# A change to a kernel

A Trainium2 kernel in raw Bass. Each change is traced through the code before it is run; then its result is given, and at the end why.

## The inputs

From the reference program:

~~~python
kernel_name = 'mk_recurrent_d1_jaxref_r8_281d79'
~~~

The reference program's inputs, by name, type and shape:

~~~text
L0_attn_x: float32 [16, 256, 128]
L0_attn_Wq: float32 [128, 128]
L0_attn_Aq: float32 [128, 8]
L0_attn_Bq: float32 [8, 128]
L0_attn_Wk: float32 [128, 128]
L0_attn_Ak: float32 [128, 8]
L0_attn_Bk: float32 [8, 128]
L0_attn_Wv: float32 [128, 128]
L0_attn_Av: float32 [128, 8]
L0_attn_Bv: float32 [8, 128]
L0_attn_Wp: float32 [128, 128]
L0_ffn_W1: float32 [8, 128, 512]
L0_ffn_b1: float32 [8, 512]
L0_ffn_W2: float32 [8, 512, 128]
L0_ffn_b2: float32 [8, 128]
L0_ffn_Wr: float32 [128, 8]
L0_ffn_br: float32 [8]
~~~

## The kernel

This version passes the check below. Parts that the changes do not touch are left out, as marked.

~~~python
from contextlib import ExitStack
import numpy as np
import concourse.bass as bass
import concourse.mybir as mybir
F32 = mybir.dt.float32
BF16 = mybir.dt.bfloat16
I32 = mybir.dt.int32
U32 = mybir.dt.uint32
ALU = mybir.AluOpType
ACT = mybir.ActivationFunctionType
AX = mybir.AxisListType
P = 128
NB, T, D = 16, 256, 128
NT = NB * T // P
H, DH = 16, 8
NP = H // 2
BLK = 64
NBLK = T // BLK
RANK = 8
LORA_SCALE = 16 / RANK
E, HID = 8, 512
NC_H = HID // P
WE = HID + NC_H * D + NC_H
WB = WE + 2 * NC_H
SLOT_TILES = (NB * T + E * (P - 1)) // P
EPS = 1e-5
LN_GROUPS = (slice(0, NT // 4), slice(NT // 4, NT))
NEG = -1e30
PLACES_Q = (slice(0, 3), slice(3, 6, 2), slice(4, 5))
PLACES_K = (slice(2, 5), slice(0, 6, 5), slice(1, 2))
TERMS = 6
CONST_ROW = 48
MAX_ROW = 54
LOADS = 4
UNITS = ([(3, (p, p + 1)) for p in range(0, NP, 2)] + [(2, (p, p + 1)) for p in range(0, NP, 2)]
         + [(1, tuple(range(p, p + 4))) for p in (0, 4)] + [(0, tuple(range(NP)))])
NU = len(UNITS)
PV_AFTER = {1: (0, 1), 3: (2, 3), 5: (4, 5), 7: (6, 7), 8: (8,), 9: (9,), 10: (10,)}
NPV = len(PV_AFTER)
XT_GROUPS = [(0, 3)] + [(t, t + 4) for t in range(3, SLOT_TILES, 4)]
XS_LOADS = ((0, 1), (1, 3), (3, len(XT_GROUPS)))
TURNS = SLOT_TILES // 3
EXPERTS_AFTER, GATE_STEP, GATE_TILES = 4, 5, 2
GATE_CHUNKS = {GATE_STEP + c: (GATE_TILES * c, GATE_TILES * (c + 1)) for c in range(8)} | {13: (16, 20), 14: (20, 28), 15: (28, 32)}
GATHERED = {i: min(4 * (i - EXPERTS_AFTER + 1), NT) for i in range(EXPERTS_AFTER, NB)}
GATE_PIECES = (5, 7, 9, 10)
GATE_STEPS = list(GATE_CHUNKS)
GATE_OF = {n: c for c, (n0, n1) in enumerate(GATE_CHUNKS.values()) for n in range(n0, n1)}
RESIDUAL_STEP = [max(b + 2, GATE_STEPS[GATE_OF[2 * b + 1]]) for b in range(NB)]
def program(nc, x, w_dense, lora, br, w_experts, const_f32, const_bf16, q_const_rows, k_const_rows, out):
    x_tiles = x.rearrange("b (j p) d -> p (b j) d", p=P)
    out_tiles = out.rearrange("b (j p) d -> p (b j) d", p=P)
    qk_dram = nc.dram_tensor("qk_parts", [NB, 2, TERMS, P, T], BF16).ap()
    xs_dram = nc.dram_tensor("sorted_rows", [SLOT_TILES * P, D], F32).ap()
    y_dram = nc.dram_tensor("expert_rows", [SLOT_TILES * P, D], F32).ap()
    const_bf16, q_const_rows, k_const_rows = (a.bitcast(BF16) for a in (const_bf16, q_const_rows, k_const_rows))
    ctx = ExitStack()
    with ctx:
        def sb(name, shape, dt=F32):
            return ctx.enter_context(nc.sbuf_tensor(name, shape, dt))
        def sem(name):
            return ctx.enter_context(nc.semaphore(name))
        bank = [ctx.enter_context(nc.psum_tensor(f"bank{i}", [P, 512], F32)) for i in range(8)]
# ... lines 64 to 78 left out
        wr_sb = dense[:, 4 * P:4 * P + E]
# ... lines 80 to 93 left out
        xnT_slot = sb("xnT_slot", [P, 2, T])
# ... lines 95 to 99 left out
        logits = sb("logits", [P, NT, E])
# ... lines 101 to 115 left out
        row_max = [sb(f"row_max{r}", [P, NBLK, NP]) for r in range(2)]
        nmax = [sb(f"nmax{r}", [P, NBLK, 3, NP], BF16) for r in range(2)]
        nmax_rem = sb("nmax_rem", [P, NBLK, NP])
# ... lines 119 to 132 left out
        gate_e = [w_slot[r][:, 0:8 * D] for r in range(2)]
        names = """weights_in x_in0 x_in1 x_in2 x_in3 zero_src zeros_out lora_ps w_eff_done experts_in
            crelu c_mm c_row_done c_bc_ps c_bc_done stats_done var_done std_done dve_seq ln_done
            xn_done xn_kept xT_ps xT_done qk_ps v_ps lg_ps part1_done rem_done part2_done part3_done v_done lg_done
            qk_out0 qk_out1 const_rows_in diag_zero vd_zero vd_one onehot_done rank_ps slots_done tile_expert_done scattered
            qd_ks_in0 qd_ks_in1 qs_kd_in0 qs_kd_in1 max_in0 max_in1 s_ps max_done mT_ps nmax1 nmax_r nmax2 nmax3 nmaxT_done
            vdiag_done st_ps exp_done pv_ps oT_done otok_ps rz_done otok_done o2T_ps o2T_done s_out_ps s_done
            w_done xs_in0 xs_in1 xs_in2 xsT_ps xsT_done h_ps bias_done h_done y_ps y_done
            gathered fz fe fd fr fg fs res_done y_out0 y_out1 y_out2 stored""".split()
        S = {n: sem(n) for n in names}
        def wait(eng, name, value):
            if not isinstance(value, int) or value > 0:
                eng.wait_ge(S[name], value)
        def lens(unit):
            n, pairs = UNITS[unit]
            return n, pairs, BLK * (n + 1)
        def attention_steps(body, eng, experts=None):
            body(0, 0, False)
            with eng.Fori(0, EXPERTS_AFTER // 2) as k:
# ... lines 152 to 158 left out
            for i in (13, 14, 15):
                body(i, i % 2, i in GATE_CHUNKS)
        def has(i, low, high):
            return not isinstance(i, int) or low <= i <= high
        def projection_steps(turn, project, eng, between=None):
            turn(0, 0, True)
            turn(1, 1, True)
            project(0, 0, True)
            turn(2, 0, False)
            project(1, 1, True)
            if between:
                between()
            with eng.Fori(1, NB // 2 - 1) as k:
                turn(k * 2 + 1, 1, False)
                project(k * 2, 0, False)
                turn(k * 2 + 2, 0, False)
                project(k * 2 + 1, 1, False)
            turn(NB - 1, 1, False)
            project(NB - 2, 0, False)
            project(NB - 1, 1, False)
        block = ctx.enter_context(nc.Block())
        @block.sync
        def _(sp):
# ... lines 182 to 216 left out
            def load_for_max(b, r):
                load_stack(q_diag[r], True, True, b, f"qd_ks_in{r}")
                load_stack(k_plain[r], False, False, b, f"qd_ks_in{r}")
            def load_for_probs(b, r):
                load_stack(q_plain[r], False, True, b, f"qs_kd_in{r}")
                load_stack(k_diag[r], True, False, b, f"qs_kd_in{r}")
            def load_max_rows(b, r):
                sp.wait_ge(S["nmaxT_done"], b + 1)
                for a in range(2):
                    rows = slice(64 * a + MAX_ROW, 64 * a + MAX_ROW + 3)
                    sp.dma_start(q_plain[r][rows], nmaxT[r][:, a * T:(a + 1) * T]).then_inc(S[f"max_in{r}"], 16)
            def store_batches(k0, k1):
                with sp.Fori(k0, k1) as k:
                    for r in range(2):
                        store_parts(k * 2 + r, r)
# ... lines 232 to 249 left out
            def load_expert(e):
                sp.dma_start(w_all[:, bass.ds(e, 1), 0:WE].rearrange("p o f -> p (o f)"),
                             w_experts[bass.ds(e, 1)].rearrange("o p f -> (o p) f")).then_inc(S["experts_in"], 16)
            def store_out(b0, b1):
                sp.wait_ge(S["res_done"], b1)
                tiles = slice(2 * b0, 2 * b1)
                sp.dma_start(out_tiles[:, tiles, :], s_all[:, tiles, :]).then_inc(S["stored"], 16)
            def step(i, r, gate):
                if has(i, 0, 14):
                    wait(sp, "st_ps", i * NU)
                    load_for_probs(i + 1, 1 - r)
                if has(i, 0, 12):
                    sp.wait_ge(S["s_ps"], (i + 2) * NU)
                    load_for_max(i + 3, 1 - r)
                if has(i, 0, 14):
                    load_max_rows(i + 1, 1 - r)
                if not isinstance(i, int) and not gate:
                    for n in range(2):
                        load_expert(i * 2 + n - 2)
                if isinstance(i, int) and i >= 13:
                    store_out(*{13: (0, 8), 14: (8, 10), 15: (10, 13)}[i])
# ... lines 271 to 279 left out
                def store_y(t, r):
                    sp.wait_ge(S["y_done"], t + 1)
                    sp.dma_start(y_dram[bass.ds(t * P, P), :], y_slot[:, r, :]).then_inc(S[f"y_out{r}"], 16)
# ... lines 283 to 301 left out
            def keep(b, r, first):
                pool.wait_ge(S["xn_done"], 2 * b + 2)
                pool.wait_ge(S["vd_one"], 2)
                pool.tensor_copy(xn_all[:, bass.ds(b * 2, 2), :], xn_slot[:, r]).then_inc(S["xn_kept"], 1)
            def third_part(b, r, first):
                if not first:
                    pool.wait_ge(S[f"qk_out{r}"], (b - r) * 40)
                pool.wait_ge(S["part2_done"], b + 1)
                pool.tensor_tensor(parts[:, r, 2], rem[:, r].rearrange("p (s t) -> p s t", s=2), parts[:, r, 1], ALU.subtract).then_inc(S["part3_done"], 1)
            projection_steps(keep, third_part, pool)
            def spread_v(b, r):
                v = v_all[:, bass.ds(b, 1)].rearrange("p o n h d -> p (o n h) d")
                pool.tensor_tensor(v_halves[r][:, :, :, 0:DH], v.unsqueeze(2).to_broadcast([P, NBLK * NP, 2, DH]),
                                   of_half.unsqueeze(1).unsqueeze(3).to_broadcast([P, NBLK * NP, 2, DH]),
                                   ALU.mult).then_inc(S["vdiag_done"], 1)
            pool.wait_ge(S["v_done"], NB)
            spread_v(0, 0)
            def scatter(tiles):
                for n in tiles:
                    pool.indirect_dma_start(xs_dram[:, :], bass.IndirectOffsetOnAxis(slot_of[:, n:n + 1], axis=0),
                                            xn_all[:, n, :], None).then_inc(S["scattered"], 16)
            def gather(tiles):
                for n in tiles:
                    pool.indirect_dma_start(y_tok[:, n, :], None, y_dram[:, :],
                                            bass.IndirectOffsetOnAxis(slot_of[:, n:n + 1], axis=0)).then_inc(S["gathered"], 16)
            def pre_gate(c):
                n0, n1 = GATE_CHUNKS[GATE_STEPS[c]]
                pool.tensor_tensor(y_tok[:, n0:n1, :], y_tok[:, n0:n1, :],
                                   c_bc[:, :].unsqueeze(1).to_broadcast([P, n1 - n0, D]), ALU.add).then_inc(S["fz"], 1)
            def gate_product(c):
                n0, n1 = GATE_CHUNKS[GATE_STEPS[c]]
                pool.wait_ge(S["fr"], len(GATE_PIECES) * (c + 1))
                pool.tensor_tensor(y_tok[:, n0:n1, :], y_tok[:, n0:n1, :],
                                   gate_e[GATE_STEPS[c] % 2][:, 0:(n1 - n0) * D].rearrange("p (j d) -> p j d", d=D), ALU.mult).then_inc(S["fg"], 1)
            def residual(b):
                tiles = slice(2 * b, 2 * b + 2)
                pool.wait_ge(S["s_done"], b + 1)
                pool.wait_ge(S["fg"], GATE_OF[2 * b + 1] + 1)
                pool.tensor_tensor(s_all[:, tiles, :], s_all[:, tiles, :], y_tok[:, tiles, :], ALU.mult).then_inc(S["fs"], 1)
                pool.wait_ge(S["fs"], b + 1)
                pool.tensor_tensor(s_all[:, tiles, :], s_all[:, tiles, :], x_all[:, tiles, :], ALU.add).then_inc(S["res_done"], 1)
# ... lines 343 to 372 left out
        def _(act):
            def deviation(group):
                g = LN_GROUPS[group]
                act.wait_ge(S["var_done"], group + 1)
                act.activation(ln[:, 4, g], ln[:, 3, g], ACT.Sqrt).then_inc(S["std_done"], 1)
            deviation(0)
            def turn_x(b, r, first):
                act.wait_ge(S["xT_ps"], b + 1)
                if not first:
                    act.wait_ge(S["lg_ps"], b - 1)
                act.activation(xnT_slot[:, r, :], bank[r][:, 0:T], ACT.Copy).then_inc(S["xT_done"], 1)
            def evacuate(b, r, first):
                act.wait_ge(S["qk_ps"], b + 1)
                if not first:
                    act.wait_ge(S[f"qk_out{r}"], (b - r) * 40)
                act.activation(parts[:, r, 0], bank[2 + r][:, :].rearrange("p (s t) -> p s t", s=2), ACT.Copy).then_inc(S["part1_done"], 1)
                act.wait_ge(S["v_ps"], b + 1)
                act.activation(v_all[:, bass.ds(b, 1)].rearrange("p o n h d -> p (o n h d)"),
                               bank[4 + r][:, 0:T], ACT.Copy).then_inc(S["v_done"], 1)
                act.wait_ge(S["rem_done"], b + 1)
                act.activation(parts[:, r, 1], rem[:, r].rearrange("p (s t) -> p s t", s=2), ACT.Copy).then_inc(S["part2_done"], 1)
            projection_steps(turn_x, evacuate, act, lambda: deviation(1))
            def max_rows(b, r):
                act.wait_ge(S["mT_ps"], b + 1)
                if has(b, 2, 15):
                    act.wait_ge(S[f"max_in{r}"], (b - r) * 16)
                act.activation(nmaxT[r][:, :], bank[5][0:3 * NP, :], ACT.Copy).then_inc(S["nmaxT_done"], 1)
            def out_o2T(b):
                act.wait_ge(S["o2T_ps"], b + 1)
                act.activation(o2T[:, :], bank[7][:, 0:2 * P], ACT.Copy).then_inc(S["o2T_done"], 1)
            def out_s(b):
                act.wait_ge(S["s_out_ps"], b + 1)
                act.activation(s_all[:, bass.ds(b * 2, 2), :], bank[7][:, 2 * P:4 * P].rearrange("p (j d) -> p j d", d=D),
                               ACT.Copy).then_inc(S["s_done"], 1)
            max_rows(0, 0)
            def gate_exp(i, r):
                if isinstance(i, int):
                    (n0, n1), c = GATE_CHUNKS[i], GATE_STEPS.index(i)
                    tiles, width = slice(n0, n1), n1 - n0
                else:
                    c = i - GATE_STEP
                    tiles, width = bass.ds(c * GATE_TILES, GATE_TILES), GATE_TILES
                act.wait_ge(S["fz"], c + 1)
                act.wait_ge(S["y_done"], SLOT_TILES)
                act.activation(gate_e[r][:, 0:width * D].rearrange("p (j d) -> p j d", d=D), y_tok[:, tiles, :],
                               ACT.Exp, scale=-1.0).then_inc(S["fe"], 1)
            def step(i, r, gate):
                for u in range(NU):
                    n, pairs, ln_u = lens(u)
                    w = ln_u * len(pairs)
                    act.wait_ge(S["st_ps"], i * NU + u + 1)
                    wait(act, "pv_ps", i * NPV)
                    act.activation(probs[:, u, 0:w], bank[2 + (u + r) % 2][:, 0:w], ACT.Exp).then_inc(S["exp_done"], 1)
                    if has(i, 0, 14) and u == 4:
                        max_rows(i + 1, 1 - r)
                    if has(i, 1, 15):
                        if u == 7:
                            out_o2T(i - 1)
                        if u == 9:
                            out_s(i - 1)
                    if gate and u == 3:
                        gate_exp(i, r)
                act.wait_ge(S["pv_ps"], (i + 1) * NPV)
                wait(act, "otok_ps", i)
                act.activation(oT[:, :], bank[4][:, :], ACT.Copy).then_inc(S["oT_done"], 1)
            def experts():
# ... lines 439 to 442 left out
                def turn_xs(g):
                    t0, t1 = XT_GROUPS[g]
                    act.wait_ge(S["xsT_ps"], g + 1)
                    act.activation(xs_all[:, t0:t1, :], bank[6 + g % 2][:, 0:(t1 - t0) * P].rearrange("p (t d) -> p t d", d=D),
                                   ACT.Copy).then_inc(S["xsT_done"], 1)
                def copy_weights(t, r):
                    e = act.value_load(tile_expert[0:1, bass.ds(t, 1)], min_val=0, max_val=E - 1)
                    wait(act, "y_ps", t - 2)
                    act.activation(w_slot[r], w_all[:, bass.ds(e, 1), :].rearrange("p o f -> p (o f)"), ACT.Copy).then_inc(S["w_done"], 1)
                copy_weights(0, 0)
                turn_xs(0)
# ... lines 454 to 470 left out
        def _(dve):
            seq = [0]
            def then(ins):
                seq[0] += 1
                ins.then_inc(S["dve_seq"], 1)
                dve.wait_ge(S["dve_seq"], seq[0])
            def moments(c):
                dve.wait_ge(S[f"x_in{c}"], 16)
                for n in range(c * NT // 4, (c + 1) * NT // 4):
                    last = dve.bn_stats(stats[:, n, :], x_all[:, n, :])
                then(last)
            def statistics(group):
                g = LN_GROUPS[group]
                mean_e, m2_e, mean_o, m2_o = (stats[:, g, c] for c in (1, 2, 4, 5))
                dve.tensor_tensor(ln[:, 0, g], mean_e, mean_o, ALU.add)
                dve.tensor_tensor(ln[:, 1, g], mean_e, mean_o, ALU.subtract)
                then(dve.tensor_tensor(ln[:, 2, g], m2_e, m2_o, ALU.add))
                then(dve.tensor_tensor(ln[:, 1, g], ln[:, 1, g], ln[:, 1, g], ALU.mult))
                then(dve.tensor_scalar(ln[:, 2, g], ln[:, 2, g], 1.0 / D, EPS, ALU.mult, ALU.add))
                dve.scalar_tensor_tensor(ln[:, 3, g], ln[:, 1, g], 0.25, ln[:, 2, g], ALU.mult, ALU.add).then_inc(S["var_done"], 1)
                dve.wait_ge(S["std_done"], group + 1)
                then(dve.reciprocal(ln[:, 5, g], ln[:, 4, g]))
                then(dve.tensor_tensor(ln[:, 6, g], ln[:, 5, g], ln[:, 5, g], ALU.mult))
                then(dve.tensor_tensor(ln[:, 6, g], ln[:, 6, g], ln[:, 3, g], ALU.mult))
                then(dve.tensor_scalar(ln[:, 6, g], ln[:, 6, g], -0.5, 1.5, ALU.mult, ALU.add))
                then(dve.tensor_tensor(rstd[:, g], ln[:, 5, g], ln[:, 6, g], ALU.mult))
                then(dve.scalar_tensor_tensor(nmr[:, g], ln[:, 0, g], -0.5, rstd[:, g], ALU.mult, ALU.mult))
# ... lines 498 to 503 left out
            then(last)
            dve.tensor_scalar(w_eff[:, 0, :], w_eff[:, 0, :], float(DH) ** -0.5, None, ALU.mult).then_inc(S["w_eff_done"], 1)
            def normalise(b, r, first):
                if not first:
                    dve.wait_ge(S["xT_ps"], b - 1)
                    dve.wait_ge(S["xn_kept"], b - 1)
                for j in range(2):
                    tile = bass.ds(b * 2 + j, 1)
                    dve.tensor_scalar(xn_slot[:, r, j, :], x_all[:, tile, :].rearrange("p o d -> p (o d)"),
                                      rstd[:, tile], nmr[:, tile], ALU.mult, ALU.add).then_inc(S["xn_done"], 1)
            def remainder(b, r, first):
                dve.wait_ge(S["part1_done"], b + 1)
                if not first:
                    dve.wait_ge(S["part3_done"], b - 1)
                dve.tensor_tensor(rem[:, r].rearrange("p (s t) -> p s t", s=2), bank[2 + r][:, :].rearrange("p (s t) -> p s t", s=2),
                                  parts[:, r, 0], ALU.subtract).then_inc(S["rem_done"], 1)
                dve.wait_ge(S["lg_ps"], b + 1)
                dve.tensor_tensor(logits[:, bass.ds(b * 2, 2), :], bank[6 + r][:, 0:2 * E].rearrange("p (j e) -> p j e", e=E),
                                  br_sb[:, :].unsqueeze(1).to_broadcast([P, 2, E]), ALU.add).then_inc(S["lg_done"], 1)
            normalise(0, 0, True)
            normalise(1, 1, True)
            moments(1)
            for b in range(2):
                normalise(b + 2, b, False)
                remainder(b, b, True)
                moments(b + 2)
            statistics(1)
            with dve.Fori(1, NB // 2 - 1) as k:
                for r in range(2):
                    normalise(k * 2 + 2 + r, r, False)
                    remainder(k * 2 + r, r, False)
            for r in range(2):
                remainder(NB - 2 + r, r, False)
            dve.wait_ge(S["lg_done"], NB)
            lg = logits[:, :, :]
            shape = [P, NT, E]
            m3 = [rt[:, c, :].rearrange("p (n e) -> p n e", e=E) for c in range(6)]
            def choose():
                iota3 = iota8.unsqueeze(1).to_broadcast(shape)
                then(dve.tensor_reduce(r32[:, 0, :], lg, AX.X, ALU.max))
                then(dve.tensor_tensor(m3[0], lg, r32[:, 0, :].unsqueeze(2).to_broadcast(shape), ALU.is_equal))
                then(dve.scalar_tensor_tensor(m3[1], m3[0], -float(E), iota3, ALU.mult, ALU.add))
                then(dve.tensor_reduce(r32[:, 1, :], m3[1], AX.X, ALU.min))
                then(dve.tensor_scalar(r32[:, 1, :], r32[:, 1, :], float(E), None, ALU.add))
                then(dve.tensor_tensor(m3[0], iota3, r32[:, 1, :].unsqueeze(2).to_broadcast(shape), ALU.is_equal))
                dve.tensor_copy(onehot_b[:, :, :], m3[0]).then_inc(S["onehot_done"], 1)
            def running_counts():
                dve.wait_ge(S["rank_ps"], 2)
                dve.memset(r32[:, 2, :], 0.0)
                then(dve.tensor_copy(m3[1], bank[7][:, NT * E:2 * NT * E].rearrange("p (n e) -> p n e", e=E)))
                for e in range(E):
                    last = dve.tensor_tensor_scan(m3[2][:, :, e], m3[1][:, :, e], r32[:, 2, :], 0.0, ALU.add, ALU.add)
                then(last)
            def segments():
                then(dve.tensor_scalar(r8[:, 0, :], m3[2][:, NT - 1, :], float(P - 1), None, ALU.add))
                then(dve.tensor_copy(r8i[:, 0, :], r8[:, 0, :]))
                then(dve.tensor_scalar(r8i[:, 1, :], r8i[:, 0, :], P.bit_length() - 1, None, ALU.arith_shift_right))
                then(dve.tensor_copy(r8[:, 1, :], r8i[:, 1, :]))
                then(dve.tensor_tensor_scan(r8[:, 2, :], r8[:, 1, :], r32[:, 2, 0:E], 0.0, ALU.add, ALU.add))
                then(dve.tensor_tensor(r8[:, 3, :], r8[:, 2, :], r8[:, 1, :], ALU.subtract))
                then(dve.tensor_scalar(r8[:, 4, :], r8[:, 3, :], float(P), None, ALU.mult))
            def token_slots():
                then(dve.tensor_tensor(m3[3], m3[2], m3[1], ALU.subtract))
                then(dve.tensor_tensor(m3[4], bank[7][:, 0:NT * E].rearrange("p (n e) -> p n e", e=E), m3[3], ALU.add))
                then(dve.tensor_tensor(m3[5], m3[4], r8[:, 4, :].unsqueeze(1).to_broadcast(shape), ALU.add))
                then(dve.tensor_tensor(m3[4], m3[5], m3[0], ALU.mult))
                then(dve.tensor_reduce(r32[:, 3, :], m3[4], AX.X, ALU.add))
                dve.tensor_copy(slot_of[:, :], r32[:, 3, :]).then_inc(S["slots_done"], 1)
            def tile_experts():
                te_shape = [1, SLOT_TILES, E]
                then(dve.tensor_tensor(te_cmp[:, :, :], iota_tile.unsqueeze(2).to_broadcast(te_shape),
                                       r8[0:1, 2, :].unsqueeze(1).to_broadcast(te_shape), ALU.is_ge))
                then(dve.tensor_reduce(te_f[:, 0, :], te_cmp[:, :, :], AX.X, ALU.add))
                then(dve.tensor_scalar(te_f[:, 1, :], te_f[:, 0, :], float(E - 1), None, ALU.min))
                dve.tensor_copy(tile_expert[:, :], te_f[:, 1, :]).then_inc(S["tile_expert_done"], 1)
            def unit_max(b, r, u):
                n, pairs, ln_u = lens(u)
                dve.wait_ge(S["s_ps"], b * NU + u + 1)
                dve.tensor_reduce(row_max[r][:, n, pairs[0]:pairs[-1] + 1],
                                  bank[(u + r) % 2][:, 0:ln_u * len(pairs)].rearrange("p (c k) -> p c k", k=ln_u),
                                  AX.X, ALU.max).then_inc(S["max_done"], 1)
            def max_parts(b, r):
                dve.wait_ge(S["max_done"], (b + 1) * NU)
                if has(b, 2, 15):
                    dve.wait_ge(S["mT_ps"], b - 1)
                dve.tensor_scalar(nmax[r][:, :, 0, :], row_max[r][:, :, :], -1.0, None, ALU.mult).then_inc(S["nmax1"], 1)
                dve.wait_ge(S["nmax1"], b + 1)
                dve.scalar_tensor_tensor(nmax_rem[:, :, :], row_max[r][:, :, :], -1.0, nmax[r][:, :, 0, :],
                                         ALU.mult, ALU.subtract).then_inc(S["nmax_r"], 1)
                dve.wait_ge(S["nmax_r"], b + 1)
                dve.tensor_copy(nmax[r][:, :, 1, :], nmax_rem[:, :, :]).then_inc(S["nmax2"], 1)
                dve.wait_ge(S["nmax2"], b + 1)
                dve.tensor_tensor(nmax[r][:, :, 2, :], nmax_rem[:, :, :], nmax[r][:, :, 1, :], ALU.subtract).then_inc(S["nmax3"], 1)
            def divide(b):
                dve.wait_ge(S["otok_ps"], b + 1)
                ov = bank[6][:, :].rearrange("p (c k) -> p c k", k=16)
                wait(dve, "o2T_ps", b)
                dve.reciprocal(rz[:, :], ov[:, :, DH]).then_inc(S["rz_done"], 1)
                dve.wait_ge(S["rz_done"], b + 1)
                dve.tensor_tensor(o_tok[:, :, :].rearrange("p j (c d) -> p (j c) d", d=DH), ov[:, :, 0:DH],
                                  rz[:, :].unsqueeze(2).to_broadcast([P, 2 * H, DH]), ALU.mult).then_inc(S["otok_done"], 1)
            choose()
            for b in range(2):
                for u in range(NU):
                    unit_max(b, b, u)
                max_parts(b, b)
            def gate_recip(i, r, u):
                c, n = (GATE_STEPS.index(i), GATE_CHUNKS[i][1] - GATE_CHUNKS[i][0]) if isinstance(i, int) else (i - GATE_STEP, GATE_TILES)
                e = gate_e[r][:, 0:n * D]
                if u == 4:
                    dve.wait_ge(S["fe"], c + 1)
                    dve.tensor_scalar(e, e, 1.0, None, ALU.add).then_inc(S["fd"], 1)
                    dve.wait_ge(S["fd"], c + 1)
                if u in GATE_PIECES:
                    w, q = n * D // len(GATE_PIECES), GATE_PIECES.index(u)
                    piece = e[:, q * w:(q + 1) * w]
                    dve.reciprocal(piece, piece).then_inc(S["fr"], 1)
            ROUTING = {1: running_counts, 4: segments, 7: token_slots, 10: tile_experts}
            def step(i, r, gate):
                for u in range(NU):
                    if has(i, 0, 13):
                        unit_max(i + 2, r, u)
                    if u == 3 and has(i, 1, 15):
                        divide(i - 1)
                    if gate:
                        gate_recip(i, r, u)
                    if isinstance(i, int) and i == 0 and u in ROUTING:
                        ROUTING[u]()
                if has(i, 0, 13):
                    max_parts(i + 2, r)
            def relu(t, r):
                dve.wait_ge(S["h_ps"], t + 1)
                wait(dve, "y_ps", t - 2)
                for c in range(NC_H):
                    last = dve.tensor_scalar(hT[:, r, c, :], bank[r][:, c * P:(c + 1) * P], w_slot[r][:, WE + c:WE + c + 1],
                                             w_slot[r][:, WE + NC_H + c:WE + NC_H + c + 1], ALU.max, ALU.add)
                last.then_inc(S["h_done"], 1)
            def keep_y(t, r, turn):
                dve.wait_ge(S["y_ps"], t + 1)
                if turn is not None:
                    dve.wait_ge(S[f"y_out{r}"], turn * 16)
                dve.tensor_copy(y_slot[:, r, :], bank[3 + r][:, 0:D]).then_inc(S["y_done"], 1)
# ... lines 646 to 669 left out
        def _(pe):
# ... lines 671 to 675 left out
            pe.wait_ge(S["w_eff_done"], 1)
            def turn(b, r, first):
                pe.wait_ge(S["xn_done"], 2 * b + 2)
                if not first:
                    pe.wait_ge(S["xT_done"], b - 1)
                for j in range(2):
                    last = pe.transpose(bank[r][:, j * P:(j + 1) * P], xn_slot[:, r, j, :], ident_f)
                last.then_inc(S["xT_ps"], 1)
            def project(b, r, first):
                pe.wait_ge(S["xT_done"], b + 1)
                if not first:
                    pe.wait_ge(S["rem_done"], b - 1)
                by_block = xnT_slot[:, r, :].rearrange("p (k i) -> p i k", k=NBLK)
                for n in range(2):
                    last = pe.matmul(bank[2 + r][:, n * T:(n + 1) * T], w_eff[:, n, :], by_block, start=(n == 0),
                                     stop=True, skip_group_check=True)
                last.then_inc(S["qk_ps"], 1)
                if not first:
                    pe.wait_ge(S["v_done"], b - 1)
                for n in range(NBLK):
                    for a in range(2):
                        last = pe.matmul(bank[4 + r][64 * a:64 * a + 64, n * BLK:(n + 1) * BLK], xnT_slot[:, r, n * BLK:(n + 1) * BLK],
                                         w_eff[:, 2, 64 * a:64 * a + 64], start=(n == 0), stop=True, skip_group_check=True)
                last.then_inc(S["v_ps"], 1)
                if not first:
                    pe.wait_ge(S["lg_done"], b - 1)
                for j in range(2):
                    last = pe.matmul(bank[6 + r][:, j * E:(j + 1) * E], xnT_slot[:, r, j * P:(j + 1) * P], wr_sb[:, :],
                                     start=(j == 0), stop=True, skip_group_check=True)
                last.then_inc(S["lg_ps"], 1)
            projection_steps(turn, project, pe)
            def count():
                pe.wait_ge(S["onehot_done"], 1)
                oh = onehot_b[:, :, :].rearrange("p n e -> p (n e)")
                pe.matmul(bank[7][:, 0:NT * E], before_b, oh, start=True, stop=True, skip_group_check=True).then_inc(S["rank_ps"], 1)
                pe.matmul(bank[7][:, NT * E:2 * NT * E], ones_b, oh, start=True, stop=True, skip_group_check=True).then_inc(S["rank_ps"], 1)
            def blocks(columns, low, high):
                return columns.rearrange("p (i k) -> p i k", k=NBLK)[:, :, low:high]
            def max_scores(b, r, u):
                n, pairs, ln_u = lens(u)
                if u == 0:
                    pe.wait_ge(S[f"qd_ks_in{r}"], (b - r) * (LOADS * 8) + LOADS * 16)
                wait(pe, "max_done", b * NU + u - 1)
                ps = bank[(u + r) % 2]
                for c, p in enumerate(pairs):
                    pe.matmul(ps[:, c * ln_u:(c + 1) * ln_u], q_diag[r][:, p].rearrange("x h t -> x (h t)")[:, n::NBLK], blocks(k_plain[r][:, p, :], 0, n + 1),
                              start=(c == 0), stop=False, skip_group_check=True)
                pe.matmul(ps[:, 0:ln_u * len(pairs)].rearrange("p (c k) -> p c k", k=ln_u)[:, :, n::n + 1], ident_b,
                          mask_qk.unsqueeze(1).to_broadcast([P, len(pairs), BLK]), start=False, stop=True,
                          skip_group_check=True).then_inc(S["s_ps"], 1)
            def scores(b, r, u):
                n, pairs, ln_u = lens(u)
                kb = NBLK - 1 - n
                if u == 0:
                    pe.wait_ge(S[f"qs_kd_in{r}"], (b - r) * (LOADS * 8) + LOADS * 16)
                    pe.wait_ge(S[f"max_in{r}"], (b - r) * 16 + 32)
                wait(pe, "exp_done", b * NU + u - 1)
                ps = bank[2 + (u + r) % 2]
                for c, p in enumerate(pairs):
                    pe.matmul(ps[:, c * ln_u:(c + 1) * ln_u], k_diag[r][:, p].rearrange("x h t -> x (h t)")[:, kb::NBLK], blocks(q_plain[r][:, p, :], kb, NBLK),
                              start=(c == 0), stop=False, skip_group_check=True)
                pe.matmul(ps[:, 0:ln_u * len(pairs)].rearrange("p (c k) -> p c k", k=ln_u)[:, :, 0::n + 1], ident_b,
                          mask_kq.unsqueeze(1).to_broadcast([P, len(pairs), BLK]), start=False, stop=True,
                          skip_group_check=True).then_inc(S["st_ps"], 1)
            def values(b, r, u):
                if u == 1:
                    pe.wait_ge(S["vdiag_done"], b + 1)
                    wait(pe, "oT_done", b)
                pe.wait_ge(S["exp_done"], b * NU + u + 1)
                for w in PV_AFTER[u]:
                    n, pairs, ln_u = lens(w)
                    kb = NBLK - 1 - n
                    for c, p in enumerate(pairs):
                        j, g = p % 4, p // 4
                        by_block = bank[4][32 * j:32 * j + 32, g * T:(g + 1) * T].rearrange("p (k i) -> p i k", k=NBLK)
                        last = pe.matmul(by_block[:, :, kb:NBLK], v_diag[r][:, kb, p, :],
                                         probs[:, w, c * ln_u:(c + 1) * ln_u], start=(kb == 0 and g == 0), stop=(kb == NBLK - 1),
                                         skip_group_check=True)
                last.then_inc(S["pv_ps"], 1)
            def turn_max(b, r):
                pe.wait_ge(S["nmax3"], b + 1)
                wait(pe, "nmaxT_done", b)
                for n in range(NBLK):
                    last = pe.matmul(bank[5][0:3 * NP, n::NBLK], nmax[r][:, n].rearrange("p c h -> p (c h)"), ident_b, start=(n == 0),
                                     stop=True, skip_group_check=True)
                last.then_inc(S["mT_ps"], 1)
            def turn_o(b):
                pe.wait_ge(S["oT_done"], b + 1)
                wait(pe, "otok_done", b)
                for j in range(2):
                    for g in range(2):
                        last = pe.transpose(bank[6][:, (j * 2 + g) * P:(j * 2 + g + 1) * P], oT[:, g * T + j * P:g * T + (j + 1) * P], ident_f)
                last.then_inc(S["otok_ps"], 1)
            def turn_o_back(b):
                pe.wait_ge(S["otok_done"], b + 1)
                wait(pe, "s_done", b)
                for j in range(2):
                    last = pe.transpose(bank[7][:, j * P:(j + 1) * P], o_tok[:, j, :], ident_f)
                last.then_inc(S["o2T_ps"], 1)
            def out_project(b):
                pe.wait_ge(S["o2T_done"], b + 1)
                for j in range(2):
                    last = pe.matmul(bank[7][:, (2 + j) * P:(3 + j) * P], o2T[:, j * P:(j + 1) * P], wp_sb[:, :],
                                     start=True, stop=True, skip_group_check=True)
                last.then_inc(S["s_out_ps"], 1)
            pe.wait_ge(S["rem_done"], NB)
            pe.wait_ge(S["v_done"], NB)
            pe.wait_ge(S["lg_done"], NB)
            count()
            for u in range(NU):
                max_scores(0, 0, u)
            for u in range(NU):
                max_scores(1, 1, u)
                if u == 1:
                    turn_max(0, 0)
            def step(i, r, gate):
                for u in range(NU):
                    scores(i, r, u)
                    if has(i, 0, 13):
                        max_scores(i + 2, r, u)
                    if u - 1 in PV_AFTER:
                        values(i, r, u - 1)
                    if has(i, 0, 14) and u == 3:
                        turn_max(i + 1, 1 - r)
                    if has(i, 1, 15):
                        if u == 1:
                            turn_o(i - 1)
                        if u == 6:
                            turn_o_back(i - 1)
                        if u == 8:
                            out_project(i - 1)
                values(i, r, NU - 1)
            def experts():
                b = EXPERTS_AFTER
                pe.wait_ge(S["max_done"], (b + 3) * NU)
                pe.wait_ge(S["exp_done"], (b + 1) * NU)
                pe.wait_ge(S["oT_done"], b + 1)
                pe.wait_ge(S["nmaxT_done"], b + 2)
                pe.wait_ge(S["s_done"], b)
                def add_row():
                    pe.wait_ge(S["crelu"], 1)
                    for e in range(E):
                        for c in range(NC_H):
                            pe.matmul(bank[5][0:1, 0:D], rb1[:, e, c:c + 1], w_all[:, e, HID + c * D:HID + (c + 1) * D],
                                      start=(e == 0 and c == 0), stop=False)
                    pe.matmul(bank[5][0:1, 0:D], ones_f[0:E, 0:1], b2_sb, start=False, stop=True).then_inc(S["c_mm"], 1)
                def spread_row():
                    pe.wait_ge(S["c_row_done"], 1)
                    pe.matmul(bank[5][:, D:2 * D], ones_f[0:1, :], c_row[:, :], start=True, stop=True).then_inc(S["c_bc_ps"], 1)
# ... lines 825 to 841 left out
                def output(t, r):
                    pe.wait_ge(S["h_done"], t + 1)
                    wait(pe, "y_done", t - 2)
                    for c in range(NC_H):
                        last = pe.matmul(bank[3 + r][:, 0:D], hT[:, r, c, :], w_slot[r][:, HID + c * D:HID + (c + 1) * D],
                                         start=(c == 0), stop=(c == NC_H - 1))
                    last.then_inc(S["y_ps"], 1)
# ... lines 849 to 872 left out
    def bf16_bits(a):
        u = np.asarray(a, np.float32).view(np.uint32)
        return ((u + 0x7fff + ((u >> 16) & 1)) >> 16).astype(np.uint16)
    def value(bits):
        return (bits.astype(np.uint32) << 16).view(np.float32)
# ... lines 878 to 901 left out
def kernel(L0_attn_x, L0_attn_Wq, L0_attn_Aq, L0_attn_Bq, L0_attn_Wk, L0_attn_Ak, L0_attn_Bk, L0_attn_Wv, L0_attn_Av,
# ... lines 903 to 905 left out
    def pair_order(w):
        w = np.asarray(w)
        return w.reshape(w.shape[0], NP, 2, DH).transpose(0, 2, 3, 1).reshape(w.shape[0], H * DH)
    def halves(w):
        w = np.asarray(w)
        return w.reshape(w.shape[0], NP, 2, DH).transpose(0, 2, 1, 3).reshape(w.shape[0], H * DH)
# ... lines 912 to 926 left out
    args = [nc.dram_tensor(n, a.shape, mybir.dt.from_np(a.dtype), kind="ExternalInput").ap() for n, a in arrays.items()]
    out = nc.dram_tensor("out", (NB, T, D), F32, kind="ExternalOutput").ap()
# ... lines 929 to 932 left out
~~~

## The check

Each version is built for the chip and then run in the instruction-level simulator with its race detector on. The run must end, and the outputs must be finite and agree with the reference within bounds. A version can fail by a data race, a semaphore race, a deadlock, NaN or inf, wrong values, a read of memory that it has not written, or a refusal by the build. The simulator fills memory that was never written with NaN and refuses most reads of bytes that still belong to an earlier tile. The race detector takes semaphore waits and drains, with what follows from them, as order. Queue order serves between TensorE's matmuls and transposes, except in the row-tile case below; on another engine it does not order a compute instruction's write after an earlier compute instruction's read, whatever the distance. It also counts as data races, when nothing orders them, two engines on one PSUM bank and 32-partition quadrant, reads included; two matmuls from different row tiles of one tiling mode into one bank and quadrant; and two Pool instructions in which different Q7 cores both read or both write the same 16 partitions, the cores being counted from each operand's start partition. A wait on an engine's compute instruction covers its earlier compute instructions. Most reads of SBUF or PSUM bytes last written under another tensor's name are refused, padding included.

## Change 1, to the kernel above

~~~diff
--- before.py
+++ after.py
@@ -37,13 +37,15 @@
 NU = len(UNITS)
 PV_AFTER = {1: (0, 1), 3: (2, 3), 5: (4, 5), 7: (6, 7), 8: (8,), 9: (9,), 10: (10,)}
 NPV = len(PV_AFTER)
+BESIDE = NB - 4
+EARLY_UNITS = {BESIDE + n: [(m // NU, m % NU) for m in range(2 * NU * n // 4, 2 * NU * (n + 1) // 4)] for n in range(4)}
 XT_GROUPS = [(0, 3)] + [(t, t + 4) for t in range(3, SLOT_TILES, 4)]
 XS_LOADS = ((0, 1), (1, 3), (3, len(XT_GROUPS)))
 TURNS = SLOT_TILES // 3
 EXPERTS_AFTER, GATE_STEP, GATE_TILES = 4, 5, 2
 GATE_CHUNKS = {GATE_STEP + c: (GATE_TILES * c, GATE_TILES * (c + 1)) for c in range(8)} | {13: (16, 20), 14: (20, 28), 15: (28, 32)}
 GATHERED = {i: min(4 * (i - EXPERTS_AFTER + 1), NT) for i in range(EXPERTS_AFTER, NB)}
-GATE_PIECES = (5, 7, 9, 10)
+GATE_PIECES = (7, 8, 9, 10)
 GATE_STEPS = list(GATE_CHUNKS)
 GATE_OF = {n: c for c, (n0, n1) in enumerate(GATE_CHUNKS.values()) for n in range(n0, n1)}
 RESIDUAL_STEP = [max(b + 2, GATE_STEPS[GATE_OF[2 * b + 1]]) for b in range(NB)]
@@ -133,7 +135,7 @@
         gate_e = [w_slot[r][:, 0:8 * D] for r in range(2)]
         names = """weights_in x_in0 x_in1 x_in2 x_in3 zero_src zeros_out lora_ps w_eff_done experts_in
             crelu c_mm c_row_done c_bc_ps c_bc_done stats_done var_done std_done dve_seq ln_done
-            xn_done xn_kept xT_ps xT_done qk_ps v_ps lg_ps part1_done rem_done part2_done part3_done v_done lg_done
+            xn_done xn_kept xT_ps xT_done qk_ps lg_ps part1_done rem_done part2_done part3_done v_done lg_done
             qk_out0 qk_out1 const_rows_in diag_zero vd_zero vd_one onehot_done rank_ps slots_done tile_expert_done scattered
             qd_ks_in0 qd_ks_in1 qs_kd_in0 qs_kd_in1 max_in0 max_in1 s_ps max_done mT_ps nmax1 nmax_r nmax2 nmax3 nmaxT_done
             vdiag_done st_ps exp_done pv_ps oT_done otok_ps rz_done otok_done o2T_ps o2T_done s_out_ps s_done
@@ -160,7 +162,7 @@
                 body(i, i % 2, i in GATE_CHUNKS)
         def has(i, low, high):
             return not isinstance(i, int) or low <= i <= high
-        def projection_steps(turn, project, eng, between=None):
+        def projection_steps(turn, project, eng, between=None, beside=None):
             turn(0, 0, True)
             turn(1, 1, True)
             project(0, 0, True)
@@ -168,14 +170,18 @@
             project(1, 1, True)
             if between:
                 between()
-            with eng.Fori(1, NB // 2 - 1) as k:
+            with eng.Fori(1, BESIDE // 2) as k:
                 turn(k * 2 + 1, 1, False)
                 project(k * 2, 0, False)
                 turn(k * 2 + 2, 0, False)
                 project(k * 2 + 1, 1, False)
-            turn(NB - 1, 1, False)
-            project(NB - 2, 0, False)
-            project(NB - 1, 1, False)
+            for b in range(BESIDE, NB):
+                if b + 1 < NB:
+                    turn(b + 1, (b + 1) % 2, False)
+                project(b, b % 2, False)
+                if beside:
+                    for n, u in EARLY_UNITS[b]:
+                        beside(n, u)
         block = ctx.enter_context(nc.Block())
         @block.sync
         def _(sp):
@@ -386,17 +392,20 @@
                 if not first:
                     act.wait_ge(S[f"qk_out{r}"], (b - r) * 40)
                 act.activation(parts[:, r, 0], bank[2 + r][:, :].rearrange("p (s t) -> p s t", s=2), ACT.Copy).then_inc(S["part1_done"], 1)
-                act.wait_ge(S["v_ps"], b + 1)
+                act.wait_ge(S["lg_ps"], b + 1)
                 act.activation(v_all[:, bass.ds(b, 1)].rearrange("p o n h d -> p (o n h d)"),
                                bank[4 + r][:, 0:T], ACT.Copy).then_inc(S["v_done"], 1)
                 act.wait_ge(S["rem_done"], b + 1)
                 act.activation(parts[:, r, 1], rem[:, r].rearrange("p (s t) -> p s t", s=2), ACT.Copy).then_inc(S["part2_done"], 1)
-            projection_steps(turn_x, evacuate, act, lambda: deviation(1))
             def max_rows(b, r):
                 act.wait_ge(S["mT_ps"], b + 1)
                 if has(b, 2, 15):
                     act.wait_ge(S[f"max_in{r}"], (b - r) * 16)
                 act.activation(nmaxT[r][:, :], bank[5][0:3 * NP, :], ACT.Copy).then_inc(S["nmaxT_done"], 1)
+            def early(n, u):
+                if (n, u) == (1, 2):
+                    max_rows(0, 0)
+            projection_steps(turn_x, evacuate, act, lambda: deviation(1), early)
             def out_o2T(b):
                 act.wait_ge(S["o2T_ps"], b + 1)
                 act.activation(o2T[:, :], bank[7][:, 0:2 * P], ACT.Copy).then_inc(S["o2T_done"], 1)
@@ -430,7 +439,7 @@
                             out_o2T(i - 1)
                         if u == 9:
                             out_s(i - 1)
-                    if gate and u == 3:
+                    if gate and u == 5:
                         gate_exp(i, r)
                 act.wait_ge(S["pv_ps"], (i + 1) * NPV)
                 wait(act, "otok_ps", i)
@@ -518,8 +527,26 @@
                 dve.tensor_tensor(rem[:, r].rearrange("p (s t) -> p s t", s=2), bank[2 + r][:, :].rearrange("p (s t) -> p s t", s=2),
                                   parts[:, r, 0], ALU.subtract).then_inc(S["rem_done"], 1)
                 dve.wait_ge(S["lg_ps"], b + 1)
-                dve.tensor_tensor(logits[:, bass.ds(b * 2, 2), :], bank[6 + r][:, 0:2 * E].rearrange("p (j e) -> p j e", e=E),
+                dve.tensor_tensor(logits[:, bass.ds(b * 2, 2), :], bank[4 + r][:, T:T + 2 * E].rearrange("p (j e) -> p j e", e=E),
                                   br_sb[:, :].unsqueeze(1).to_broadcast([P, 2, E]), ALU.add).then_inc(S["lg_done"], 1)
+            def unit_max(b, r, u, first_bank=0):
+                n, pairs, ln_u = lens(u)
+                dve.wait_ge(S["s_ps"], b * NU + u + 1)
+                dve.tensor_reduce(row_max[r][:, n, pairs[0]:pairs[-1] + 1],
+                                  bank[first_bank + (u + r) % 2][:, 0:ln_u * len(pairs)].rearrange("p (c k) -> p c k", k=ln_u),
+                                  AX.X, ALU.max).then_inc(S["max_done"], 1)
+            def max_parts(b, r):
+                dve.wait_ge(S["max_done"], (b + 1) * NU)
+                if has(b, 2, 15):
+                    dve.wait_ge(S["mT_ps"], b - 1)
+                dve.tensor_scalar(nmax[r][:, :, 0, :], row_max[r][:, :, :], -1.0, None, ALU.mult).then_inc(S["nmax1"], 1)
+                dve.wait_ge(S["nmax1"], b + 1)
+                dve.scalar_tensor_tensor(nmax_rem[:, :, :], row_max[r][:, :, :], -1.0, nmax[r][:, :, 0, :],
+                                         ALU.mult, ALU.subtract).then_inc(S["nmax_r"], 1)
+                dve.wait_ge(S["nmax_r"], b + 1)
+                dve.tensor_copy(nmax[r][:, :, 1, :], nmax_rem[:, :, :]).then_inc(S["nmax2"], 1)
+                dve.wait_ge(S["nmax2"], b + 1)
+                dve.tensor_tensor(nmax[r][:, :, 2, :], nmax_rem[:, :, :], nmax[r][:, :, 1, :], ALU.subtract).then_inc(S["nmax3"], 1)
             normalise(0, 0, True)
             normalise(1, 1, True)
             moments(1)
@@ -528,12 +555,18 @@
                 remainder(b, b, True)
                 moments(b + 2)
             statistics(1)
-            with dve.Fori(1, NB // 2 - 1) as k:
+            with dve.Fori(1, BESIDE // 2) as k:
                 for r in range(2):
                     normalise(k * 2 + 2 + r, r, False)
                     remainder(k * 2 + r, r, False)
-            for r in range(2):
-                remainder(NB - 2 + r, r, False)
+            for b in range(BESIDE, NB):
+                if b + 2 < NB:
+                    normalise(b + 2, b % 2, False)
+                remainder(b, b % 2, False)
+                for n, u in EARLY_UNITS[b]:
+                    unit_max(n, n, u, 6)
+                    if u == NU - 1:
+                        max_parts(n, n)
             dve.wait_ge(S["lg_done"], NB)
             lg = logits[:, :, :]
             shape = [P, NT, E]
@@ -576,24 +609,6 @@
                 then(dve.tensor_reduce(te_f[:, 0, :], te_cmp[:, :, :], AX.X, ALU.add))
                 then(dve.tensor_scalar(te_f[:, 1, :], te_f[:, 0, :], float(E - 1), None, ALU.min))
                 dve.tensor_copy(tile_expert[:, :], te_f[:, 1, :]).then_inc(S["tile_expert_done"], 1)
-            def unit_max(b, r, u):
-                n, pairs, ln_u = lens(u)
-                dve.wait_ge(S["s_ps"], b * NU + u + 1)
-                dve.tensor_reduce(row_max[r][:, n, pairs[0]:pairs[-1] + 1],
-                                  bank[(u + r) % 2][:, 0:ln_u * len(pairs)].rearrange("p (c k) -> p c k", k=ln_u),
-                                  AX.X, ALU.max).then_inc(S["max_done"], 1)
-            def max_parts(b, r):
-                dve.wait_ge(S["max_done"], (b + 1) * NU)
-                if has(b, 2, 15):
-                    dve.wait_ge(S["mT_ps"], b - 1)
-                dve.tensor_scalar(nmax[r][:, :, 0, :], row_max[r][:, :, :], -1.0, None, ALU.mult).then_inc(S["nmax1"], 1)
-                dve.wait_ge(S["nmax1"], b + 1)
-                dve.scalar_tensor_tensor(nmax_rem[:, :, :], row_max[r][:, :, :], -1.0, nmax[r][:, :, 0, :],
-                                         ALU.mult, ALU.subtract).then_inc(S["nmax_r"], 1)
-                dve.wait_ge(S["nmax_r"], b + 1)
-                dve.tensor_copy(nmax[r][:, :, 1, :], nmax_rem[:, :, :]).then_inc(S["nmax2"], 1)
-                dve.wait_ge(S["nmax2"], b + 1)
-                dve.tensor_tensor(nmax[r][:, :, 2, :], nmax_rem[:, :, :], nmax[r][:, :, 1, :], ALU.subtract).then_inc(S["nmax3"], 1)
             def divide(b):
                 dve.wait_ge(S["otok_ps"], b + 1)
                 ov = bank[6][:, :].rearrange("p (c k) -> p c k", k=16)
@@ -603,14 +618,10 @@
                 dve.tensor_tensor(o_tok[:, :, :].rearrange("p j (c d) -> p (j c) d", d=DH), ov[:, :, 0:DH],
                                   rz[:, :].unsqueeze(2).to_broadcast([P, 2 * H, DH]), ALU.mult).then_inc(S["otok_done"], 1)
             choose()
-            for b in range(2):
-                for u in range(NU):
-                    unit_max(b, b, u)
-                max_parts(b, b)
             def gate_recip(i, r, u):
                 c, n = (GATE_STEPS.index(i), GATE_CHUNKS[i][1] - GATE_CHUNKS[i][0]) if isinstance(i, int) else (i - GATE_STEP, GATE_TILES)
                 e = gate_e[r][:, 0:n * D]
-                if u == 4:
+                if u == 6:
                     dve.wait_ge(S["fe"], c + 1)
                     dve.tensor_scalar(e, e, 1.0, None, ALU.add).then_inc(S["fd"], 1)
                     dve.wait_ge(S["fd"], c + 1)
@@ -618,7 +629,8 @@
                     w, q = n * D // len(GATE_PIECES), GATE_PIECES.index(u)
                     piece = e[:, q * w:(q + 1) * w]
                     dve.reciprocal(piece, piece).then_inc(S["fr"], 1)
-            ROUTING = {1: running_counts, 4: segments, 7: token_slots, 10: tile_experts}
+            choose()
+            ROUTING = {3: running_counts, 5: segments, 7: token_slots, 9: tile_experts}
             def step(i, r, gate):
                 for u in range(NU):
                     if has(i, 0, 13):
@@ -692,18 +704,15 @@
                 last.then_inc(S["qk_ps"], 1)
                 if not first:
                     pe.wait_ge(S["v_done"], b - 1)
+                    pe.wait_ge(S["lg_done"], b - 1)
                 for n in range(NBLK):
                     for a in range(2):
                         last = pe.matmul(bank[4 + r][64 * a:64 * a + 64, n * BLK:(n + 1) * BLK], xnT_slot[:, r, n * BLK:(n + 1) * BLK],
                                          w_eff[:, 2, 64 * a:64 * a + 64], start=(n == 0), stop=True, skip_group_check=True)
-                last.then_inc(S["v_ps"], 1)
-                if not first:
-                    pe.wait_ge(S["lg_done"], b - 1)
                 for j in range(2):
-                    last = pe.matmul(bank[6 + r][:, j * E:(j + 1) * E], xnT_slot[:, r, j * P:(j + 1) * P], wr_sb[:, :],
-                                     start=(j == 0), stop=True, skip_group_check=True)
+                    last = pe.matmul(bank[4 + r][:, T + j * E:T + (j + 1) * E], xnT_slot[:, r, j * P:(j + 1) * P], wr_sb[:, :],
+                                     start=False, stop=True, skip_group_check=True)
                 last.then_inc(S["lg_ps"], 1)
-            projection_steps(turn, project, pe)
             def count():
                 pe.wait_ge(S["onehot_done"], 1)
                 oh = onehot_b[:, :, :].rearrange("p n e -> p (n e)")
@@ -711,12 +720,12 @@
                 pe.matmul(bank[7][:, NT * E:2 * NT * E], ones_b, oh, start=True, stop=True, skip_group_check=True).then_inc(S["rank_ps"], 1)
             def blocks(columns, low, high):
                 return columns.rearrange("p (i k) -> p i k", k=NBLK)[:, :, low:high]
-            def max_scores(b, r, u):
+            def max_scores(b, r, u, first_bank=0):
                 n, pairs, ln_u = lens(u)
                 if u == 0:
                     pe.wait_ge(S[f"qd_ks_in{r}"], (b - r) * (LOADS * 8) + LOADS * 16)
                 wait(pe, "max_done", b * NU + u - 1)
-                ps = bank[(u + r) % 2]
+                ps = bank[first_bank + (u + r) % 2]
                 for c, p in enumerate(pairs):
                     pe.matmul(ps[:, c * ln_u:(c + 1) * ln_u], q_diag[r][:, p].rearrange("x h t -> x (h t)")[:, n::NBLK], blocks(k_plain[r][:, p, :], 0, n + 1),
                               start=(c == 0), stop=False, skip_group_check=True)
@@ -778,16 +787,15 @@
                     last = pe.matmul(bank[7][:, (2 + j) * P:(3 + j) * P], o2T[:, j * P:(j + 1) * P], wp_sb[:, :],
                                      start=True, stop=True, skip_group_check=True)
                 last.then_inc(S["s_out_ps"], 1)
+            def early(n, u):
+                max_scores(n, n, u, 6)
+                if (n, u) == (1, 1):
+                    turn_max(0, 0)
+            projection_steps(turn, project, pe, None, early)
+            pe.wait_ge(S["xT_done"], NB)
             pe.wait_ge(S["rem_done"], NB)
             pe.wait_ge(S["v_done"], NB)
             pe.wait_ge(S["lg_done"], NB)
-            count()
-            for u in range(NU):
-                max_scores(0, 0, u)
-            for u in range(NU):
-                max_scores(1, 1, u)
-                if u == 1:
-                    turn_max(0, 0)
             def step(i, r, gate):
                 for u in range(NU):
                     scores(i, r, u)
@@ -797,6 +805,8 @@
                         values(i, r, u - 1)
                     if has(i, 0, 14) and u == 3:
                         turn_max(i + 1, 1 - r)
+                    if isinstance(i, int) and i == 0 and u == 2:
+                        count()
                     if has(i, 1, 15):
                         if u == 1:
                             turn_o(i - 1)
~~~

### Trace

1. Hunks in order.
 - Constants: `BESIDE = 12`; `EARLY_UNITS` spreads 22 units over b=12..15; `GATE_PIECES` becomes (7, 8, 9, 10).
 - Semaphore `v_ps` is dropped.
 - `projection_steps`: the loop now ends at `BESIDE // 2`, the last four batches are unrolled, and there is a `beside` callback.
 - ACT: the v copy waits on `lg_ps`; `max_rows(0, 0)` moves into the projections, reading bank 5; `gate_exp` moves to u=5.
 - DVE: logits are read from `bank[4 + r][:, T:T + 2 * E]`; `unit_max` and `max_parts` move up, with early units in banks 6/7; `choose()` and `ROUTING` are touched.
 - PE: logits matmuls go to bank 4+r with `start=False`; early `max_scores` use banks 6/7; `turn_max(0, 0)` is early, in bank 5; `xT_done` is awaited; `count()` moves to step 0, u=2.

2. Unit schedule. `m // NU, m % NU` with NU=11 gives:
 - b=12: m=0..4
 - b=13: m=5..10, ending at (0,10)
 - b=14: m=11..15, that is (1,0)..(1,4)
 - b=15: m=16..21

 All 22 units appear once on PE and on DVE, in the same order. The new loop covers k=1..5, so project runs for 2..11 and turn reaches 12; the unrolled part turns 13, 14, 15 and projects 12..15. DVE normalises up to 13 in its loop, then 14 and 15. The counts agree.

3. Do the `start=False` logits add to old data? The v matmuls with n=0 have `start=True` on partitions 0:64 and 64:128. The Trainium skill's PSUM page says such a matmul clears the bits of the whole 2 KiB bank over the quadrants written. Columns 256:272 therefore have clear bits and the first logits write overwrites; j=0 and j=1 use disjoint columns. Values are right. `lg_done` and `v_done` >= b-1 are awaited before the v matmuls, which guards reuse.

4. Do the ACT v copy and the DVE logits read now share bank 4+r? Both wait only on `lg_ps >= b + 1`. For b=2, ACT does `part1_done`, then waits `lg_ps` >= 3 and reads bank 4 columns 0:256 on 128 partitions. DVE waits `part1_done` >= 3, performs the remainder, waits `lg_ps` >= 3 and reads bank 4 columns 256:272. ACT waits `rem_done` only after its v copy, and DVE never waits `v_done` there. Nothing orders these two reads of one bank and quadrant. The PSUM page counts reads against reads as a collision, and the check counts it as a data race. It exists from b=0 (bank 4) onwards, on every batch.

5. Is there an indirect order for step 4? ACT's v copy comes after its own `part1_done`; DVE's logits read comes after `rem_done`. The only ACT event DVE takes is part1, before the v copy. The only DVE event ACT takes before the copy is an older one. At b=0 neither side has more. The race stands. Formerly logits were in bank 6+r, apart from v.

6. Early `max_scores` in banks 6/7: are these free? Logits no longer use them, and the first `count()` comes later. (0,0) uses bank 6 and (1,0) uses bank 7; reuse waits `max_done >= b * NU + u - 1`. At (1,0) that is 10, so units 0..9 are read; (0,9) was bank 7 and is done, while (0,10) in bank 6 is not touched. Closed. The loads behind `qd_ks_in0` are issued in sync lines left out, so whether they precede the last stores is not decidable here.

7. `turn_max(0, 0)` at (1,1), in b=14, writes bank 5 partitions 0:24. It waits `nmax3 >= 1`, DVE's signal at the end of b=13. Who last read bank 5? On ACT, the v copy of b=13, signalled by `v_done` 14. Of ACT's signals project(14) waited only `v_done` >= 13 and `xT_done` >= 15; turn_x(14) precedes evacuate(13) on ACT. No printed wait covers that copy.

8. After `turn_max`, project(15) writes v into `bank[5]`. It waits `xT_done` >= 16, `rem_done` >= 14, `v_done` >= 14, `lg_done` >= 14. ACT's `max_rows(0, 0)` reads bank 5 after evacuate(14), that is after `v_done` 15. turn_x(15) is issued before evacuate(14), so `xT_done` 16 does not cover it. `nmaxT_done` is not waited. This is a second unordered pair, and it could also spoil the row maxima.

9. Is `choose()` run once? The context line `choose()` before `def gate_recip` stays, and `+            choose()` is added before `ROUTING`. It runs twice. The first run raises `onehot_done` to 1, which lets `count()` read `onehot_b`; the second run writes `onehot_b` again, with equal values and no wait on PE. That is another unordered write against a read.

10. Deadlock at step 0? PE u=0 waits `max_done` 21, u=1 waits 22 and u=2 waits 23; DVE reaches `unit_max(2, 0, 0)` after choose, without a PE wait. `count()` at u=2 precedes `max_scores(2, 0, 3)`, and DVE `running_counts` at u=3 waits `rank_ps` 2. No cycle. Bank 7 early readers precede `onehot_done` on DVE, so `count()` is ordered after them.

11. Gate: ACT at u=5 gives `fe`, DVE takes it at u=6, and pieces at 7..10 give four `fr` per chunk. The pool's `len(GATE_PIECES) * (c + 1)` still matches.

12. Bank 0/1 reuse by `max_scores(2, ...)` is closed by `pe.wait_ge(S["xT_done"], NB)`. Banks 2/3 are closed by `rem_done`.

13. Weighing: the bank 4+r read pair of step 4 is met at the first batches, on every schedule unordered. Bank 5 (steps 7, 8) and `onehot_b` come later. Wrong values from step 8 depend on timing and come after. No shape or operand seems illegal. The forecast is a data race, a PSUM bank conflict among them.

Verdict before the run: it fails with a data race (chance of passing: 3 in 100).

### Result

The version failed with a data race.

~~~text
PsumBankConflict: PSUM bank conflict (core 0): DVE READ(bank4) and the earlier Activation READ(bank4) both use PSUM bank 4, partitions 0-31, and nothing orders them: the earlier instruction is Activation instruction #5 and engine DVE is only synchronized with Activation instructions through #4.
Prior Instruction I-1156 : ACT Activation wait:S[lg_ps]>=1 out=[dt.float32@v_all_set:[[4096, 128], [1, 256]]] in=[dt.float32@bank4_set:[[512, 128], [1, 256]], 0, 1, 0] func=ActivationFunctionType.Copy  update:S[v_done]++1
Current Instruction I-2020 : DVE TensorTensor wait:S[lg_ps]>=1 out=[dt.float32@logits_set:[[256, 128], [1, 16]]] in=[dt.float32@bank4_set+256:[[512, 128], [1, 16]], dt.float32@br_sb_set:[[8, 128], [0, 2], [1, 8]]] op=AluOpType.add  update:S[lg_done]++1
  F
~~~

## Trying a fix

Step 4 found it: ACT #5 (I-1156) copies `v_all`, DVE I-2020 reads logits, both from bank 4 behind only `lg_ps>=1`. DVE must wait for `v_done`; `nmax3` then carries step 7's order. Step 8 needs `nmaxT_done` before `project(15)`; step 9 needs one `choose()`.

~~~diff
--- before.py
+++ after.py
@@ -528,4 +528,5 @@
                                   parts[:, r, 0], ALU.subtract).then_inc(S["rem_done"], 1)
                 dve.wait_ge(S["lg_ps"], b + 1)
+                dve.wait_ge(S["v_done"], b + 1)
                 dve.tensor_tensor(logits[:, bass.ds(b * 2, 2), :], bank[4 + r][:, T:T + 2 * E].rearrange("p (j e) -> p j e", e=E),
                                   br_sb[:, :].unsqueeze(1).to_broadcast([P, 2, E]), ALU.add).then_inc(S["lg_done"], 1)
@@ -630,5 +631,4 @@
                     piece = e[:, q * w:(q + 1) * w]
                     dve.reciprocal(piece, piece).then_inc(S["fr"], 1)
-            choose()
             ROUTING = {3: running_counts, 5: segments, 7: token_slots, 9: tile_experts}
             def step(i, r, gate):
@@ -706,4 +706,6 @@
                     pe.wait_ge(S["v_done"], b - 1)
                     pe.wait_ge(S["lg_done"], b - 1)
+                if isinstance(b, int) and b == NB - 1:
+                    pe.wait_ge(S["nmaxT_done"], 1)
                 for n in range(NBLK):
                     for a in range(2):
~~~

The v copy comes before ACT's `rem_done` wait, so the new DVE wait closes no cycle. `turn_max(0, 0)` precedes `project(15)` on PE, and `max_rows(0, 0)` needs only batch 14, so the second wait can also be met. Bank 5 and `onehot_b` are then ordered. The remaining risk is the left-out sync order: loads behind `qd_ks_in0` issued after the last stores would deadlock. `store_batches(k0, k1)` suggests that they are issued earlier. Chance of passing: 82 in 100.

The patched version failed with a data race.

~~~text
PsumBankConflict: PSUM bank conflict (core 0): Activation READ(bank5) and the earlier DVE READ(bank5) both use PSUM bank 5, partitions 0-31, and nothing orders them: the earlier instruction is DVE instruction #144 and engine Activation is only synchronized with DVE instructions through #143. Two engines may not access one 2048-byte PSUM bank within the same 32-partition quadrant at the same time, reads included and whether or not their bytes overlap (here partitions 0-127 on DVE and 0-23 on Activation): the bank is one single-ported RAM per partition and the hardware does not arbitrate. On trn2 the NEFF runs to completion and NRT reports TRAINIUM_NC_ERROR_TYPE_PSUM_COLLISION (NRT_EXEC_COMPLETED_WITH_ERR, code 1004), a colliding read can return corrupted data and a colliding Activation or DVE write is mostly dropped; measured for every pairing of a PE write, an Activation read or write and a DVE read or write in one block, clean across quadrants and across banks. Order the two with a semaphore wait, or put them on different banks. (neuron-cc's scheduler fences such pairs, in a pass co
~~~

### A second try, on top of the first

The first fault, the bank 4 pair, is gone, and another now shows. ACT's read of bank 5 on partitions 0-23 is `max_rows`; DVE #144, on 0-127, is likely batch 15's logits read. The change adds `max_rows(0, 0)` to ACT's `early`, but the old call before `def gate_exp` stays. It runs after `evacuate(15)`, whose `rem_done` wait covers only DVE's subtraction, #143; its `mT_ps` and `v_done` grounds give no order after the logits read. It would also copy batch 15's v as maxima and raise `nmaxT_done` to 2 too soon. A wait would order the read but leave wrong data and count, so the old call must go. `max_rows(1, 1)` in step 0 is covered: PE waits `lg_done` 16 before `turn_max(1, 1)`.

~~~diff
--- before.py
+++ after.py
@@ -414,5 +414,4 @@
                 act.activation(s_all[:, bass.ds(b * 2, 2), :], bank[7][:, 2 * P:4 * P].rearrange("p (j d) -> p j d", d=D),
                                ACT.Copy).then_inc(S["s_done"], 1)
-            max_rows(0, 0)
             def gate_exp(i, r):
                 if isinstance(i, int):
~~~

One `max_rows` per batch remains, so `nmaxT_done` counts batches again. The early call follows `mT_ps` 1, which follows `nmax3` 1 and DVE's logits read of batch 13; PE writes bank 5 for batch 15 only after `nmaxT_done` 1. No new wait is added. What remains is the left-out sync order of loads and stores, where a deadlock or a further race could still be hidden. Chance of passing: 86 in 100.

The patched version passed the check.

The passing run confirms that deleting the old `max_rows(0, 0)` call removed the last fault that the check found; the loads left open in the forecasts did not deadlock. The patched version was not run on a chip. The patch cures the faults and keeps the change; the logits add gives up its overlap with the v copy. "step 9 needs one `choose()`" is false: `max_done` 23 already ordered `count()`. "Bank 5 and `onehot_b` are then ordered" is false of bank 5: the old `max_rows(0, 0)` call still read it, unordered with DVE. No run tested the `nmaxT_done` wait alone.

## Why change 1 failed

The deciding rule is in the check and the Trainium skill's PSUM page: two engines on one bank and quadrant conflict unless something orders them, reads included and disjoint columns too. Before the change the logits lay in `bank[6 + r]`, away from v.

The second fault falls under the same rule. A wait for an engine's compute instruction covers that instruction and its earlier compute instructions, not the next read of the bank. Before the change the single `max_rows(0, 0)` call was paired with the one `turn_max(0, 0)`, and DVE's logits reads were in `bank[6 + r]`, not in bank 5.

A chip could be harmed: the page measured ScalarE reads against VectorE reads raising `PSUM_COLLISION`, mostly with wrong data, and in the first pair one semaphore releases both, so the reads can overlap. This kernel on a chip: not run.

The trace in hindsight. The forecast was right, by steps 4 and 5.

Step 1 is false: "`max_rows(0, 0)` moves into the projections". The old call after `out_s` stayed, so `max_rows(0, 0)` was issued twice. The trace missed this, and the first try did too; its run brought it out.

Step 9 is false: "another unordered write against a read". `choose()` does run twice, but `count()` follows `max_scores(2, 0, 2)`, which waits `max_done >= 23`. That increment follows both choices on DVE. Deleting one call in the first try saved repeated work and mended no race.

Steps 7 and 8 recount correctly. In the patched version DVE's `v_done` wait reaches `turn_max(0, 0)` through `nmax3`, and `nmaxT_done >= 1` stands before v of batch 15. Failures from these two pairs were not run.

Step 6 left the loads open on omitted lines; the passing run shows that they arrive.

To carry over. When a change packs two results into one PSUM bank, list every engine that reads the bank and check for an order between reads on different engines that share a quadrant, since disjoint columns and a shared producer semaphore do not order them. When a call is moved earlier, check that the old call is gone.
